# Two-layer graph network: edge attention, then relational message sums with GRU

A Trainium2 kernel in raw Bass, and a series of changes to it. Each change is traced through the code, then its result is given.

Node rows are normalised and projected window by window (49 windows of 128 rows); key/value and skip rows go to DRAM tables while queries stay in `qx`. Layer 0 walks 880 edge tiles in 55 groups of 16: gpsimd gathers key/value rows into a 20-slot `ring` through indices held in `iring`, the vector engine forms logits and running maxima, the scalar engine takes exponentials, and the tensor engine sums tiles into PSUM banks that are added into `acc`. After GELU, residuals and norms give `h2_tab`, layer 1 gathers its rows through the same ring, sums them per target together with relation counts, and applies a GRU. Every engine runs its own program, and counted semaphores order the shared buffers. If the edges are not in order of target, a counting sort runs first.

## The inputs

The reference program's inputs, by name, type and shape:

~~~text
x: float32 [6250, 256]
src: int32 [106250]
dst: int32 [106250]
edge_type_16: int32 [106250]
L0_gnn_Wq: float32 [256, 256]
L0_gnn_bq: float32 [256]
L0_gnn_Wk: float32 [256, 256]
L0_gnn_bk: float32 [256]
L0_gnn_Wv: float32 [256, 256]
L0_gnn_bv: float32 [256]
L0_gnn_Wskip: float32 [256, 256]
L0_gnn_bskip: float32 [256]
L0_gnn_gamma: float32 [256]
L0_gnn_beta: float32 [256]
L1_gnn_relvectors: float32 [16, 256]
L1_gnn_w_ih: float32 [768, 256]
L1_gnn_w_hh: float32 [768, 256]
L1_gnn_b_ih: float32 [768]
L1_gnn_b_hh: float32 [768]
~~~

## The kernel

This version passes the check below. Parts that the changes do not touch are left out, as marked.

~~~python
from contextlib import ExitStack
import concourse.bass as bass
from concourse import mybir
ALU = mybir.AluOpType
ACT = mybir.ActivationFunctionType
AX = mybir.AxisListType
F32 = mybir.dt.float32
BF16 = mybir.dt.bfloat16
I32 = mybir.dt.int32
P = 128
N = 6250
H = 256
HEADS = 8
D = H // HEADS
E = 106250
RELS = 16
NB = -(-N // P)
NLAST = N - (NB - 1) * P
NPAIR = NB // 2
NP = NB * P
BLOCKS = -(-E // P)
GROUP = P // HEADS
TILES = -(-(BLOCKS + NB - 1) // GROUP) * GROUP
GROUPS = TILES // GROUP
EROWS = TILES - NB + 1
EPAD = EROWS * P - E
KC = -(-TILES // P)
KROWS = KC * P
RING = 20
RCH = RING // 4
PAD_DST = 8000.0
BIG = 1e30
SCALE = 1.0 / float(D) ** 0.5
EPS = 1e-5
EF = 850
EP = E // EF
AW = H + RELS
LW = H + HEADS
def gnn_kernel(nc, x, src, dst, etype, wq, bq, wk, bk, wv, bv, wskip, bskip, gamma, beta,
               rel, w_ih, w_hh, b_ih, b_hh, out):
    ctx = ExitStack()
    with ctx:
        def sb(name, shape, dt=F32):
            return ctx.enter_context(nc.sbuf_tensor(name, shape, dt))
        def sem(name):
            return ctx.enter_context(nc.semaphore(name))
        def dram(name, shape, dt=F32):
            return nc.dram_tensor(name, shape, dt).ap()
# ... lines 49 to 62 left out
        MT = sb("MT", [P, GROUP * P])
# ... lines 64 to 96 left out
        bank = [ctx.enter_context(nc.psum_tensor(f"bank{i}", [P, 512], F32)) for i in range(8)]
        o = 0
        def carve(n):
            nonlocal o
            v = ring[:, o:o + n]
            o += n
            return v
# ... lines 104 to 133 left out
        def carve_a(n):
            nonlocal o
            v = av[:, o:o + n]
            o += n
            return v
# ... lines 139 to 179 left out
        S = {n: sem(n) for n in (
# ... lines 181 to 191 left out
        def pair(name):
            return [sem(f"{name}{u}") for u in range(2)]
# ... lines 194 to 206 left out
        s1 = [sem(f"s1_{v}") for v in range(4)]
        a1 = [sem(f"a1_{v}") for v in range(4)]
        def each_window(eng, step):
            with eng.Fori(0, NPAIR) as i:
                for u in range(2):
                    step(2 * i + u, i, u)
            step(NB - 1, NPAIR, 0)
        def win_rows(tab, n):
            return tab[bass.ds(n * P, P), :]
        def windows_of(eng, tiles):
            _, v = nc.values_load_multi_w_load_instructions(
                brow[0:1, bass.ds(tiles, 4)], [eng.engine], min_val=0, max_val=NB - 1,
                skip_runtime_bounds_check_because="windows are counts of at most NB - 1 thresholds")
            return list(v)
        block = ctx.enter_context(nc.Block())
        b_rz = [t[0:1, :, :].rearrange("p u n -> p (u n)") for t in (prod, pv)]
        SB = BLOCKS - 1
        SREST = E - SB * P
        def sort_loads(sp):
            def load(r, step, rows, both):
                sp.wait_ge(S["sort_step"], step)
                for a, given in enumerate((dst, src, etype)):
                    sp.dma_start(s_col[0:rows, a:a + 1], given[bass.ds(r * P, rows)].rearrange("(p a) -> p a", a=1), allow_slow_non_contiguous=True).then_inc(S["sort_ld"], 16)
                sp.dma_start(s_row[:, 0:rows], dst[bass.ds(r * P, rows)].rearrange("(a n) -> a n", a=1).to_broadcast([P, rows])).then_inc(S["sort_ld"], 16)
            for base in (0, BLOCKS):
                with sp.Fori(0, SB) as r:
                    load(r, r + base, P, base)
                load(SB, SB + base, SREST, base)
        def sort_vector(v):
# ... lines 236 to 238 left out
            def one_hots(k, rows):
                v.wait_ge(S["sort_ld"], 64 * (k + 1))
                q = 8 * k
                nc.vector.tensor_scalar(s_lo[0:rows, 0:1], s_col[0:rows, 0:1], P - 1, None, ALU.bitwise_and).then_inc(S["sort_oh"], 1)
                nc.vector.tensor_scalar(s_lo[0:rows, 1:2], s_col[0:rows, 0:1], 7, None, ALU.logical_shift_right).then_inc(S["sort_oh"], 1)
                nc.vector.tensor_scalar(s_lor[:, 0:rows], s_row[:, 0:rows], P - 1, None, ALU.bitwise_and).then_inc(S["sort_oh"], 1)
                v.wait_ge(S["sort_oh"], q + 3)
                nc.vector.tensor_copy(s_f[0:rows, 0:2], s_lo[0:rows, 0:2]).then_inc(S["sort_oh"], 1)
                v.wait_ge(S["sort_oh"], q + 4)
                nc.vector.tensor_scalar(s_ol[0:rows, :], iota_b[0:rows, :], s_f[0:rows, 0:1], None, ALU.is_equal).then_inc(S["sort_oh"], 1)
                nc.vector.tensor_scalar(s_oh[0:rows, :], iota_b[0:rows, 0:NB], s_f[0:rows, 1:2], None, ALU.is_equal).then_inc(S["sort_oh"], 1)
                nc.vector.tensor_scalar(s_olt[:, 0:rows], s_lor[:, 0:rows], iota_p[:, 0:1], None, ALU.is_equal).then_inc(S["sort_oh"], 1)
                nc.vector.tensor_copy(s_posf[0:rows, :], s_col[0:rows, 0:1]).then_inc(S["sort_oh"], 1)
            def count(k, rows):
                v.wait_ge(S["sort_cnt"], k + 1)
                nc.vector.tensor_tensor(s_base, s_base, bank[0][:, 0:NB], ALU.add).then_inc(S["sort_step"], 1)
            def pass0(k, rows):
                one_hots(k, rows)
                count(k, rows)
                v.wait_ge(S["sort_step"], k + 1)
# ... lines 259 to 290 left out
        def sort_tensor(pe):
            pe.wait_ge(S["sort_init"], 2)
            def counts(k, rows):
                pe.wait_ge(S["sort_oh"], 8 * (k + 1))
                pe.wait_ge(S["sort_step"], k)
                return nc.tensor.matmul(bank[0][:, 0:NB], s_ol[0:rows, :], s_oh[0:rows, :], start=True, stop=True)
            def pass0(k, rows):
                counts(k, rows).then_inc(S["sort_cnt"], 1)
            with pe.Fori(0, SB) as r:
                pass0(r, P)
            pass0(SB, SREST)
            pe.wait_ge(S["sort_step"], BLOCKS)
            nc.tensor.matmul(bank[1][:, 0:NB], ones[:, :], s_base, start=True, stop=True)
            nc.tensor.matmul(bank[2][:, 0:NB], s_triu, s_base, start=True, stop=True).then_inc(S["sort_hist"], 1)
            pe.wait_ge(S["sort_base"], 4)
            def pass1(k, rows):
                counts(k, rows)
                nc.tensor.matmul(bank[3][0:rows, 0:NB], s_olt[:, 0:rows], s_base, start=True, stop=True).then_inc(S["sort_cnt"], 1)
            with pe.Fori(0, SB) as r:
                pass1(r + BLOCKS, P)
            pass1(SB + BLOCKS, SREST)
        def sort_gpsimd(p):
            p.wait_ge(S["checked"], 2)
            nc.gpsimd.affine_select(out=s_tri, in_=ones[:, :], compare_op=ALU.is_gt, fill=0.0, base=0, pattern=[[-1, P]], channel_multiplier=1).then_inc(S["sort_tri"], 1)
            nc.gpsimd.affine_select(out=s_triu, in_=ones[:, :], compare_op=ALU.is_gt, fill=0.0, base=0, pattern=[[1, P]], channel_multiplier=-1).then_inc(S["sort_tri"], 1)
            def place(r, rows):
                p.wait_ge(S["sort_pos"], 5 * (r + 1))
                p.nop(nofuse=True)
                for a, tab in enumerate((e_dst, e_src, e_typ)):
                    p.indirect_dma_start(out=tab.rearrange("r e -> (r e)").rearrange("(n a) -> n a", a=1),
                                         out_offset=bass.IndirectOffsetOnAxis(ap=s_posi[0:rows, 0:1], axis=0),
                                         in_=s_col[0:rows, a:a + 1], in_offset=None).then_inc(S["sort_scat"], 16)
                p.wait_ge(S["sort_scat"], 48 * (r + 1))
            with p.Fori(0, SB) as r:
                place(r, P)
            place(SB, SREST)
            p.sem_inc(S["copied"], 48)
        def row_stats(v, rows, done, std_sem, norm_sem):
            with v.Fori(0, NB) as n:
                nc.vector.bn_stats(stats[:, n, :], rows(n)).then_inc(S["chain2"], 1)
            v.wait_ge(S["chain2"], NB)
            aggregate(v, done, std_sem, norm_sem)
        def aggregate(v, done, std_sem, norm_sem):
            nc.vector.tensor_tensor(mv[:, :, 0], stats[:, :, 1], stats[:, :, 4], ALU.add).then_inc(S[done], 1)
            nc.vector.tensor_tensor(mv[:, :, 1], stats[:, :, 2], stats[:, :, 5], ALU.add).then_inc(S[done], 1)
            nc.vector.tensor_tensor(std[:, :], stats[:, :, 1], stats[:, :, 4], ALU.subtract).then_inc(S[done], 1)
            v.wait_ge(S[done], 3)
            nc.vector.tensor_scalar(mv[:, :, 0], mv[:, :, 0], 0.5, None, ALU.mult).then_inc(S[done], 1)
            nc.vector.tensor_tensor(std[:, :], std[:, :], std[:, :], ALU.mult).then_inc(S[done], 1)
            v.wait_ge(S[done], 5)
            nc.vector.tensor_scalar(std[:, :], std[:, :], 0.25, None, ALU.mult).then_inc(S[done], 1)
            v.wait_ge(S[done], 6)
            nc.vector.scalar_tensor_tensor(mv[:, :, 1], mv[:, :, 1], 1.0 / H, std[:, :], ALU.mult, ALU.add).then_inc(S[done], 1)
            v.wait_ge(S[std_sem], 1)
            nc.vector.reciprocal(rstd[:, :], std[:, :]).then_inc(S[norm_sem], 1)
            v.wait_ge(S[norm_sem], 1)
            nc.vector.scalar_tensor_tensor(nmr[:, :], mv[:, :, 0], -1.0, rstd[:, :], ALU.mult, ALU.mult).then_inc(S[norm_sem], 1)
        @block.sync
        def _(sp):
            sp.dma_start(qx[:, 0:NB - 1, :], x[0:(NB - 1) * P, :].rearrange("(n p) h -> p n h", p=P)).then_inc(S["xload"], 16)
            sp.wait_ge(S["xpad"], 1)
            sp.dma_start(qx[0:NLAST, NB - 1, :], x[(NB - 1) * P:N, :]).then_inc(S["xload"], 16)
            for m, (w, b) in enumerate(((wk, bk), (wv, bv), (wq, bq), (wskip, bskip))):
                sp.dma_start(w0[:, :, m, :], w.rearrange("(c p) n -> p c n", p=P)).then_inc(S["wload"], 16)
# ... lines 355 to 373 left out
            sp.wait_ge(S["dlset"], 1)
            sp.dma_start(dlast[:, 0:KC - 1], e_dst[0:(KC - 1) * P, P - 1:P].rearrange("(c p) e -> p (c e)", p=P), allow_slow_non_contiguous=True).then_inc(S["ldlast"], 16)
            sp.dma_start(dlast[0:EROWS - (KC - 1) * P, KC - 1:KC], e_dst[(KC - 1) * P:EROWS, P - 1:P], allow_slow_non_contiguous=True).then_inc(S["ldlast"], 16)
            sp.wait_ge(S["winidx"], 1)
            sp.dma_start(b_tab, bki[:, :]).then_inc(S["bstored"], 16)
            sp.wait_ge(S["bstored"], 16)
            sp.dma_start(brow[0:1, :], b_tab.rearrange("p c -> (p c)").rearrange("(a n) -> a n", a=1)).then_inc(S["browld"], 16)
            def store_rows(n, i, u):
                sp.wait_ge(kvout, n + 1)
                sp.dma_start(win_rows(kv_tab, n), kv_st[:, u, :]).then_inc(kvst[u], 16)
                sp.wait_ge(skout[u], i + 1)
                sp.dma_start(win_rows(hs_tab, n), hs_st[:, u, :]).then_inc(hsst[u], 16)
            each_window(sp, store_rows)
            sp.wait_ge(S["bylist"], 5)
            sp.dma_start(dl_tab.rearrange("(p c) e -> p c e", c=KC), gdl).then_inc(S["listst"], 16)
            for h in range(HEADS):
                sp.dma_start(st_tab.rearrange("(p c h) e -> h p c e", c=KC, h=HEADS)[h], gstart).then_inc(S["listst"], 16)
            sp.wait_ge(S["listst"], 16 * (1 + HEADS))
            dl_rows = dl_tab.rearrange("(g t) e -> g (t e)", t=GROUP)
            with sp.Fori(0, GROUPS) as g:
                sp.wait_ge(S["mt_built"], 4 * g)
                sp.dma_start(dlb[:, :], dl_rows[bass.ds(g, 1), :].to_broadcast([P, GROUP * P])).then_inc(S["dlload"], 16)
                sp.wait_ge(S["scan_done"], g)
                sp.dma_start(sf[:, :], st_tab[bass.ds(g * P, P), :]).then_inc(S["sfload"], 16)
            sp.wait_ge(S["l0done"], 1)
            sp.dma_start(gam, gamma.rearrange("(a n) -> a n", a=1).to_broadcast([P, H])).then_inc(S["gload"], 16)
            sp.dma_start(bet, beta.rearrange("(a n) -> a n", a=1).to_broadcast([P, H])).then_inc(S["gload"], 16)
            def load_hs(n, i, u):
                sp.wait_ge(n_y[u], i)
                sp.dma_start(hs_ld[:, u, :], win_rows(hs_tab, n)).then_inc(n_ld[u], 16)
            each_window(sp, load_hs)
            with sp.Fori(0, NPAIR) as i:
                for u in range(2):
                    sp.wait_ge(x_1[u], i)
                    sp.dma_start(x_ld[:, u, :], win_rows(x, 2 * i + u)).then_inc(x_ldd[u], 16)
            sp.wait_ge(x_1[0], NPAIR)
            sp.dma_start(x_ld[0:NLAST, 0, :], x[(NB - 1) * P:N, :]).then_inc(x_ldd[0], 16)
            def store_h2(n, i, u):
                sp.wait_ge(h2_r, n + 1)
                sp.dma_start(win_rows(h2_tab, n), tmpa[:, u, :]).then_inc(h2_s[u], 16)
            each_window(sp, store_h2)
            sp.dma_start(wraw, w_ih.rearrange("(a p) k -> p a k", p=P)).then_inc(S["grw"], 16)
# ... lines 416 to 428 left out
            def load_h2(n, i, u):
                sp.wait_ge(u_st[u], 16 * i)
                sp.dma_start(h2_ld[:, u, :], win_rows(h2_tab, n)).then_inc(u_ld[u], 16)
            def store_out(n, i, u, rows=P):
                sp.wait_ge(u_o, n + 1)
                sp.dma_start(out[bass.ds(n * P, rows), :], nt[0:rows, u, :]).then_inc(u_st[u], 16)
# ... lines 435 to 444 left out
            sp.wait_ge(u_st[0], 16 * (NPAIR + 1))
            sp.wait_ge(u_st[1], 16 * NPAIR)
        @block.gpsimd
        def _(p):
            nc.gpsimd.memset(ones[:], 1.0).then_inc(S["const"], 1)
            nc.gpsimd.iota(iota_b[:, :], pattern=[[1, P]], base=0, channel_multiplier=0, allow_small_or_imprecise_dtypes=True).then_inc(S["const"], 1)
            nc.gpsimd.iota(iota_p[:, :], pattern=[[0, 1]], base=0, channel_multiplier=1, allow_small_or_imprecise_dtypes=True).then_inc(S["const"], 1)
            nc.gpsimd.iota(thr[:, :], pattern=[[P, 48]], base=P, channel_multiplier=0, allow_small_or_imprecise_dtypes=True).then_inc(S["const"], 1)
            nc.gpsimd.iota(iob[:, :], pattern=[[1, 48]], base=1, channel_multiplier=0, allow_small_or_imprecise_dtypes=True).then_inc(S["const"], 1)
            nc.gpsimd.iota(tidx[:, :], pattern=[[1, KC]], base=0, channel_multiplier=KC, allow_small_or_imprecise_dtypes=True).then_inc(S["const"], 1)
            p.wait_ge(S["const"], 6)
            nc.gpsimd.affine_select(out=ident[:, :], in_=ones[:, :], compare_op=ALU.is_equal, fill=0.0, base=0, pattern=[[-1, P]], channel_multiplier=1).then_inc(S["const"], 1)
            p.wait_ge(S["flagged"], 1)
            unordered = p.value_load(flagi[0:1, 0:1], min_val=0, max_val=1)
            with p.If(unordered > 0):
                sort_gpsimd(p)
            p.wait_ge(S["winidx"], 1)
            for c in range(KC):
                for a, tab in enumerate((e_dst, e_src, e_typ)):
                    p.indirect_dma_start(out=gi[a][:, c, :], out_offset=None, in_=tab,
                                         in_offset=bass.IndirectOffsetOnAxis(ap=rki[:, c:c + 1], axis=0)).then_inc(S["blocks"], 16)
            def gathers(tab, width, sems, done, before):
                def indices(first, i):
                    nc.gpsimd.tensor_copy(iring[:, 4 * i:4 * i + 4], scol[:, bass.ds(first, 4)]).then_inc(S["idx"], 1)
                def turn(it, wait_free):
                    for s in range(RING):
                        v = s % 4
                        if s >= 4 or wait_free:
                            p.wait_ge(sems[v], 16 * (it * RCH + s // 4))
                        if v == 0:
                            p.wait_ge(S["idx"], it * RCH + s // 4 + 1 + before)
                        if v == 3:
                            indices(it * RING + s + 1, (s // 4 + 1) % RCH)
                        if wait_free:
                            done(it, s)
                            p.nop(nofuse=True)
                        p.indirect_dma_start(out=ring[:, s * width:(s + 1) * width], out_offset=None, in_=tab,
                                             in_offset=bass.IndirectOffsetOnAxis(ap=iring[:, s:s + 1], axis=0)).then_inc(sems[v], 16)
                p.wait_ge(S["idx"], before)
                indices(0, 0)
                turn(0, False)
                with p.Fori(1, TILES // RING) as it:
                    turn(it, True)
                for v in range(4):
                    p.wait_ge(sems[v], 16 * TILES // 4)
            p.wait_ge(S["tposed"], 4 * KC)
            for u in range(2):
                p.wait_ge(kvst[u], 16 * (NPAIR + (u == 0)))
                p.wait_ge(hsst[u], 16 * (NPAIR + (u == 0)))
            gathers(kv_tab, 2 * H, gath, lambda it, s: p.wait_ge(S["pv_done"], it * RING + s + 1 - RING), 0)
            for u in range(2):
                p.wait_ge(h2_s[u], 16 * (NPAIR + (u == 0)))
            gathers(h2_tab, H, gath1, lambda it, s: p.wait_ge(s1[s % 4], it * RCH + s // 4 + 1 - RCH), TILES // 4 + 1)
        @block.scalar
        def _(act):
            act.wait_ge(S["epsset"], 1)
            act.wait_ge(S["mvdone"], 7)
            nc.scalar.activation(std[:, :], mv[:, :, 1], ACT.Sqrt, bias=eps_c[:, 0:1]).then_inc(S["stddone"], 1)
            act.wait_ge(S["normed"], 2)
            def norm_relu(n, i, u):
                act.wait_ge(hsst[u], 16 * i)
                nc.scalar.activation(hs_st[:, u, 0:H], qx[:, n, :], ACT.Relu, bias=nmr[:, bass.ds(n, 1)], scale=rstd[:, bass.ds(n, 1)]).then_inc(hrelu, 1)
            def move_hT(n, i, u):
                act.wait_ge(hTp, n + 1)
                act.wait_ge(proj[u], i)
                nc.scalar.copy(hT[:, u, :], bank[u][:, 0:H]).then_inc(hTs[u], 1)
            def both(n, i, u):
                norm_relu(n, i, u)
                move_hT(n, i, u)
            each_window(act, both)
            with act.Fori(0, GROUPS) as g:
                act.wait_ge(S["mdiff_ready"], g + 1)
                nc.scalar.activation(resc[:, :], mdiff[:, :], ACT.Exp, scale=SCALE).then_inc(S["resc_ready"], 1)
                act.wait_ge(S["d_ready"], g + 1)
                act.wait_ge(s_done[0], GROUP // 2 * g)
                act.wait_ge(s_done[1], GROUP // 2 * g)
                nc.scalar.activation(Pg[:, :, :], Dg[:, :, :], ACT.Exp, scale=SCALE).then_inc(S["p_ready"], 1)
            def gelu(n, i, u):
                act.wait_ge(n_agg, n + 1)
                nc.scalar.activation(tmpb[:, u, :], tmpa[:, u, :], ACT.Gelu).then_inc(n_gelu[u], 1)
            each_window(act, gelu)
            act.wait_ge(S["mvdone2"], 7)
            nc.scalar.activation(std[:, :], mv[:, :, 1], ACT.Sqrt, bias=eps_c[:, 0:1]).then_inc(S["std2"], 1)
            act.wait_ge(S["norm2"], 2)
            def norm_y(n, i, u):
                act.wait_ge(x_1[u], i)
                nc.scalar.activation(tmpa[:, u, :], acc[:, n, 0:H], ACT.Identity, bias=nmr[:, bass.ds(n, 1)], scale=rstd[:, bass.ds(n, 1)]).then_inc(x_z, 1)
            each_window(act, norm_y)
            act.wait_ge(S["mvdone3"], 7)
            nc.scalar.activation(std[:, :], mv[:, :, 1], ACT.Sqrt, bias=eps_c[:, 0:1]).then_inc(S["std3"], 1)
            act.wait_ge(S["norm3"], 2)
            def norm_h2(n, i, u):
                act.wait_ge(h2_s[u], 16 * i)
                nc.scalar.activation(tmpa[:, u, :], qx[:, n, :], ACT.Relu, bias=nmr[:, bass.ds(n, 1)], scale=rstd[:, bass.ds(n, 1)]).then_inc(h2_r, 1)
            each_window(act, norm_h2)
            def move_T(n, i, u):
                act.wait_ge(u_t[u], i)
                nc.scalar.copy(acc_st[:, u, :], acc[:, n, :]).then_inc(u_cp, 1)
                act.wait_ge(u_t[u], i + 1)
                act.wait_ge(u_g[u], i)
                nc.scalar.copy(aT[:, u, :], bank[u][:, :])
                nc.scalar.copy(cT[0:RELS, u, :], bank[6 + u][0:RELS, 0:P]).then_inc(u_ts[u], 1)
            def gates(n, i, u):
                act.wait_ge(u_g[u], i + 1)
                nc.scalar.activation(rzs[:, u, :], bank[2 + u][:, :], ACT.Sigmoid).then_inc(u_sg[u], 1)
                act.wait_ge(u_n[u], i + 1)
                act.wait_ge(u_st[u], 16 * i)
                nc.scalar.activation(nt[:, u, :], ng[:, u, :], ACT.Tanh).then_inc(u_tn[u], 1)
            def gru(n, i, u):
                move_T(n, i, u)
                gates(n, i, u)
            act.wait_ge(S["l1done"], 1)
            each_window(act, gru)
        @block.vector
        def _(v):
            nc.vector.memset(qx[96:P, NB - 1, :], 0.0).then_inc(S["xpad"], 1)
            nc.vector.memset(padi[0:1, 0, :], int(PAD_DST)).then_inc(S["padset"], 1)
            nc.vector.memset(padi[0:1, 1, :], 0).then_inc(S["padset"], 1)
            nc.vector.memset(dlast[:, :], int(PAD_DST)).then_inc(S["dlset"], 1)
            nc.vector.memset(flag[:, :], 0.0).then_inc(S["checked"], 1)
            nc.vector.memset(eps_c[:, :], EPS).then_inc(S["epsset"], 1)
# ... lines 566 to 570 left out
            v.wait_ge(S["order_sum"], 1)
            nc.vector.tensor_scalar(flagi[0:1, 0:1], bank[7][0:1, 0:1], 0.0, None, ALU.is_gt).then_inc(S["flagged"], 1)
            v.wait_ge(S["xload"], 32)
            row_stats(v, lambda n: qx[:, n, :], "mvdone", "stddone", "normed")
# ... lines 575 to 578 left out
            v.wait_ge(S["ldlast"], 32)
            v.wait_ge(S["const"], 7)
            nc.vector.tensor_copy(dlastf[:, :], dlast[:, :]).then_inc(S["winpos"], 1)
            v.wait_ge(S["winpos"], 1)
# ... lines 583 to 600 left out
            def evacuate(n, i, u):
                v.wait_ge(proj[u], i + 1)
                v.wait_ge(kvst[u], 16 * i)
                nc.vector.tensor_tensor(kv_st[:, u, :], bank[2 + u][:, :], bias0[:, 0:2, :].rearrange("p a n -> p (a n)"), ALU.add).then_inc(kvout, 1)
                nc.vector.tensor_tensor(qx[:, n, :], bank[4 + u][:, 0:H], bias0[:, 2, :], ALU.add)
                nc.vector.tensor_tensor(hs_st[:, u, H:2 * H], bank[4 + u][:, H:2 * H], bias0[:, 3, :], ALU.add).then_inc(skout[u], 1)
# ... lines 607 to 633 left out
            def ring_at(g, i, u):
                return ring[:, bass.ds(((4 * g + i) % RCH) * (4 * 2 * H) + u * 2 * H, 2 * H)]
            def build_MT(g, i):
                if i == 0:
                    v.wait_ge(S["dlload"], 16 * (g + 1))
                    v.wait_ge(S["cg_ready"], g)
                nc.vector.tensor_scalar(MT[:, i * 512:(i + 1) * 512], dlb[:, i * 512:(i + 1) * 512], iota_p[:, 0:1], None, ALU.is_equal).then_inc(S["mt_built"], 1)
            def logit_mul(g, j, at):
                u = j % 2
                v.wait_ge(gath[j % 4], 16 * (4 * g + j // 4 + 1))
                v.wait_ge(S["qg_ready"], GROUP * g + j + 1)
                v.wait_ge(red_done[u], 8 * g + j // 2)
                nc.vector.tensor_tensor(prod[:, u, :], at[:, 0:H], bank[u][:, 0:H], ALU.mult).then_inc(prod_done[u], 1)
            def logit_sum(g, j):
                u = j % 2
                v.wait_ge(prod_done[u], 8 * g + j // 2 + 1)
                nc.vector.tensor_reduce(Lg[:, j, :], prod[:, u, :].rearrange("p (h d) -> p h d", d=D), AX.X, ALU.add).then_inc(red_done[u], 1)
            def build_M(g, j):
                nc.vector.tensor_scalar(Mg[:, j, :], iota_b[:, :], dcol[:, bass.ds(g * GROUP + j, 1)], None, ALU.is_equal).then_inc(S["m_built"], 1)
            def weigh(g, j, at):
                u = j % 2
                if j == 0:
                    v.wait_ge(S["p_ready"], g + 1)
                v.wait_ge(s_done[u], 8 * g + j // 2)
                nc.vector.tensor_tensor(pv[:, u, :].rearrange("p (h d) -> p h d", d=D), at[:, H:2 * H].rearrange("p (h d) -> p h d", d=D),
                                        Pg[:, j, :].rearrange("p (h a) -> p h a", a=1).to_broadcast([P, HEADS, D]), ALU.mult).then_inc(S["pv_done"], 1)
            def add_sums(g, j, b):
                u = j % 2
                v.wait_ge(s_done[u], 8 * g + j // 2 + 1)
                if j:
                    v.wait_ge(acc_done[1 - u], 8 * g + (j + 1) // 2)
                else:
                    v.wait_ge(acc_done[1 - u], 8 * g)
                nc.vector.tensor_tensor(acc[:, b, 0:LW], acc[:, b, 0:LW], bank[2 + u][:, 0:LW], ALU.add).then_inc(acc_done[u], 1)
            def maxima(g):
                v.wait_ge(S["lt_ready"], g + 1)
                v.wait_ge(S["sfload"], 16 * (g + 1))
                nc.vector.tensor_tensor_scan(Fg[:, :], sf[:, :], bank[4][:, 0:P], -BIG, ALU.add, ALU.max).then_inc(S["scan_done"], 1)
                v.wait_ge(S["ft_ready"], g + 1)
                last = lastc[:, bass.ds(g * GROUP, GROUP)].rearrange("p (t a) -> p t a", a=1)
                nc.vector.tensor_tensor(r2[:, :, 0:HEADS], bank[5][:, 0:P].rearrange("p (t h) -> p t h", h=HEADS),
                                        last.to_broadcast([P, GROUP, HEADS]), ALU.mult).then_inc(S["r2_ready"], 1)
                nc.vector.tensor_copy(r2[:, :, HEADS:HEADS + 1], last).then_inc(S["r2_ready"], 1)
                bs = []
                for i in range(4):
# ... lines 679 to 681 left out
                base = (GROUP + 2) * g
                nc.vector.tensor_scalar(absent[:, :], mt[:, :, HEADS], 1.0, BIG, ALU.subtract, ALU.mult).then_inc(S["mupd"], 1)
                nc.vector.tensor_copy(mold[:, :], mrun[:, bs[0], :]).then_inc(S["mupd"], 1)
                for j in range(GROUP):
                    v.wait_ge(S["mupd"], base + 2 + j)
                    nc.vector.scalar_tensor_tensor(mrun[:, bs[j], :], mt[:, j, 0:HEADS], absent[:, j:j + 1], mrun[:, bs[j], :], ALU.add, ALU.max).then_inc(S["mupd"], 1)
                v.wait_ge(S["mupd"], base + 2 + GROUP)
                nc.vector.tensor_tensor(mdiff[:, :], mold[:, :], mrun[:, bs[0], :], ALU.subtract).then_inc(S["mdiff_ready"], 1)
                v.wait_ge(S["resc_ready"], g + 1)
                v.wait_ge(acc_done[0], 8 * g)
                v.wait_ge(acc_done[1], 8 * g)
                sums = acc[:, bs[0], :]
                nc.vector.tensor_tensor(sums[:, 0:H].rearrange("p (h d) -> p h d", d=D), sums[:, 0:H].rearrange("p (h d) -> p h d", d=D),
                                        resc[:, :].rearrange("p (h a) -> p h a", a=1).to_broadcast([P, HEADS, D]), ALU.mult).then_inc(S["acc_resc"], 1)
                nc.vector.tensor_tensor(sums[:, H:LW], sums[:, H:LW], resc[:, :], ALU.mult).then_inc(S["acc_resc"], 1)
                v.wait_ge(S["cg_ready"], g + 1)
                nc.vector.tensor_tensor(Dg[:, :, :], Lg[:, :, :], bank[7][:, 0:P].rearrange("p (t h) -> p t h", h=HEADS), ALU.subtract).then_inc(S["d_ready"], 1)
                v.wait_ge(S["acc_resc"], 2 * (g + 1))
                v.wait_ge(S["d_ready"], g + 1)
            def first_half(g):
                for j in range(GROUP):
                    if j % 4 == 0:
                        build_MT(g, j // 4)
                    logit_mul(g, j, ring_at(g, j // 4, j % 4))
                    logit_sum(g, j)
                    build_M(g, j)
                maxima(g)
# ... lines 709 to 727 left out
                    bs = windows_of(v, g * GROUP + j)
                weigh(g, j, ring_at(g, j // 4, j % 4))
                add_sums(g, j, bs[j % 4])
            v.wait_ge(acc_done[1], 8 * GROUPS)
            v.wait_ge(acc_done[0], 8 * GROUPS)
            nc.vector.tensor_scalar(acc[:, :, H:LW], acc[:, :, H:LW], 1e-30, None, ALU.max).then_inc(S["l0done"], 1)
            v.wait_ge(S["l0done"], 1)
            def attention_out(n, i, u):
# ... lines 736 to 739 left out
                nc.vector.tensor_tensor(tmpa[:, u, :].rearrange("p (h d) -> p h d", d=D), acc[:, n, 0:H].rearrange("p (h d) -> p h d", d=D),
                                        linv[:, u, :].rearrange("p (h a) -> p h a", a=1).to_broadcast([P, HEADS, D]), ALU.mult).then_inc(n_lin, 1)
                v.wait_ge(n_lin, 3 * n + 2)
                nc.vector.tensor_tensor(tmpa[:, u, :], tmpa[:, u, :], hs_ld[:, u, H:2 * H], ALU.add).then_inc(n_agg, 1)
                v.wait_ge(n_gelu[u], i + 1)
                nc.vector.tensor_tensor(acc[:, n, 0:H], hs_ld[:, u, 0:H], tmpb[:, u, :], ALU.add).then_inc(n_lin, 1)
                v.wait_ge(n_lin, 3 * n + 3)
                nc.vector.bn_stats(stats[:, n, :], acc[:, n, 0:H]).then_inc(n_y[u], 1)
            each_window(v, attention_out)
            v.wait_ge(n_y[0], NPAIR + 1)
            v.wait_ge(n_y[1], NPAIR)
            aggregate(v, "mvdone2", "std2", "norm2")
            v.wait_ge(S["gload"], 32)
            def residual(n, i, u, rows=P):
                v.wait_ge(x_z, n + 1)
                v.wait_ge(x_ldd[u], 16 * (i + 1))
                nc.vector.tensor_tensor(tmpb[:, u, :], tmpa[:, u, :], gam, ALU.mult).then_inc(n_lin, 1)
                k0 = 3 * NB + 3 * n
                v.wait_ge(n_lin, k0 + 1)
                nc.vector.tensor_tensor(tmpb[:, u, :], tmpb[:, u, :], bet, ALU.add).then_inc(n_lin, 1)
                v.wait_ge(n_lin, k0 + 2)
                nc.vector.tensor_tensor(qx[:, n, :], tmpb[:, u, :], x_ld[:, u, :], ALU.add).then_inc(n_lin, 1)
                v.wait_ge(n_lin, k0 + 3)
                nc.vector.bn_stats(stats[:, n, :], qx[:, n, :]).then_inc(x_1[u], 1)
# ... lines 764 to 780 left out
            v.wait_ge(S["brz"], 32)
            nc.vector.tensor_tensor(b_rz[0], b_rz[0], b_rz[1], ALU.add).then_inc(S["brzsum"], 1)
            def one_hots(t, c, w):
                v.wait_ge(s1[w], c)
                nc.vector.tensor_scalar(Mg[:, w, :], iota_b[:, :], dcol[:, bass.ds(t, 1)], None, ALU.is_equal)
                nc.vector.tensor_scalar(t1h[:, w, :], iota_b[:, 0:RELS], tcol[:, bass.ds(t, 1)], None, ALU.is_equal).then_inc(m1[w], 1)
            def add_msgs(c, w, b):
                v.wait_ge(s1[w], c + 1)
                if w:
                    v.wait_ge(a1[w - 1], c + 1)
                else:
                    v.wait_ge(a1[3], c)
                nc.vector.tensor_tensor(acc[:, b, :], acc[:, b, :], bank[w][:, 0:AW], ALU.add).then_inc(a1[w], 1)
            for w in range(4):
                one_hots(w, 0, w)
# ... lines 796 to 801 left out
            bs = windows_of(v, 4 * c)
            for w in range(4):
                add_msgs(c, w, bs[w])
            v.wait_ge(a1[3], c + 1)
            nc.vector.memset(flag[:, :], 0.0).then_inc(S["l1done"], 1)
            def gru(n, i, u):
                v.wait_ge(u_g[u], i + 1)
                v.wait_ge(u_sg[u], i + 1)
                v.wait_ge(u_ld[u], 16 * (i + 1))
                nc.vector.tensor_tensor(ng[:, u, :], rzs[:, u, 0:H], bank[4 + u][:, H:2 * H], ALU.mult).then_inc(u_lv, 1)
                v.wait_ge(u_lv, 4 * n + 1)
                nc.vector.tensor_tensor(ng[:, u, :], ng[:, u, :], bank[4 + u][:, 0:H], ALU.add).then_inc(u_n[u], 1)
                v.wait_ge(u_tn[u], i + 1)
                nc.vector.tensor_tensor(ng[:, u, :], h2_ld[:, u, :], nt[:, u, :], ALU.subtract).then_inc(u_lv, 1)
                v.wait_ge(u_lv, 4 * n + 2)
                nc.vector.tensor_tensor(ng[:, u, :], ng[:, u, :], rzs[:, u, H:2 * H], ALU.mult).then_inc(u_lv, 1)
                v.wait_ge(u_lv, 4 * n + 3)
                nc.vector.tensor_tensor(nt[:, u, :], nt[:, u, :], ng[:, u, :], ALU.add).then_inc(u_lv, 1)
                v.wait_ge(u_lv, 4 * n + 4)
                nc.vector.tensor_tensor(nt[:, u, :], nt[:, u, :], qx[:, n, :], ALU.add).then_inc(u_o, 1)
            each_window(v, gru)
        @block.tensor
        def _(pe):
            pe.wait_ge(S["const"], 7)
            pe.wait_ge(S["checked"], 2)
            nc.tensor.matmul(bank[7][:, 0:1], ones[:, :], flag[:, 0:1], start=True, stop=True).then_inc(S["order_sum"], 1)
            pe.wait_ge(S["flagged"], 1)
            unordered = pe.value_load(flagi[0:1, 0:1], min_val=0, max_val=1)
            with pe.If(unordered > 0):
                sort_tensor(pe)
            pe.wait_ge(S["winpos"], 2 + KC)
            nc.tensor.matmul(bank[7][:, 0:48], ones[:, :], nlast[:, :], start=True, stop=True).then_inc(S["lastcnt"], 1)
            pe.wait_ge(S["wload"], 128)
            def project(n, i, u):
                pe.wait_ge(hrelu, n + 1)
                pe.wait_ge(hTs[u], i)
                for c in range(2):
                    last = nc.tensor.transpose(bank[u][:, c * P:(c + 1) * P], hs_st[:, u, c * P:(c + 1) * P], ident[:, :])
                last.then_inc(hTp, 1)
                pe.wait_ge(hTs[u], i + 1)
                pe.wait_ge(skout[u], i)
                for m, b in ((0, bank[2 + u]), (2, bank[4 + u])):
                    for c in range(2):
                        last = nc.tensor.matmul(b[:, :], hT[:, u, c * P:(c + 1) * P], w0[:, c, m:m + 2, :].rearrange("p m n -> p (m n)"), start=c == 0, stop=c == 1)
                last.then_inc(proj[u], 1)
            each_window(pe, project)
            pe.wait_ge(S["bylist"], 5)
            k = 0
            for a in range(4):
# ... lines 851 to 857 left out
            def gather_q(g, j, b):
                u = j % 2
                if j % 4 == 0:
                    pe.wait_ge(S["mt_built"], 4 * g + j // 4 + 1)
                pe.wait_ge(prod_done[u], 8 * g + j // 2)
                nc.tensor.matmul(bank[u][:, 0:H], MT[:, j * P:(j + 1) * P], qx[:, b, :], start=True, stop=True).then_inc(S["qg_ready"], 1)
            def sum_tile(g, j):
                u = j % 2
                pe.wait_ge(S["pv_done"], GROUP * g + j + 1)
                pe.wait_ge(acc_done[u], 8 * g + j // 2)
                nc.tensor.matmul(bank[2 + u][:, 0:H], Mg[:, j, :], pv[:, u, :], start=True, stop=True)
                nc.tensor.matmul(bank[2 + u][:, H:LW], Mg[:, j, :], Pg[:, j, :], start=True, stop=True).then_inc(s_done[u], 1)
            def maxima(g, bs):
                pe.wait_ge(red_done[0], 8 * (g + 1))
# ... lines 872 to 885 left out
            def first_half(g, with_last):
                bs = []
                for j in range(GROUP):
                    if j % 4 == 0:
                        bs += windows_of(pe, g * GROUP + j)
                    gather_q(g, j, bs[j])
                    if with_last:
                        if j == 0:
                            pe.wait_ge(S["p_ready"], g)
                        sum_tile(g - 1, j)
                maxima(g, bs)
# ... lines 897 to 921 left out
            with pe.Fori(0, TILES // 4) as c:
                for w in range(4):
                    pe.wait_ge(m1[w], c + 1)
                    pe.wait_ge(gath1[w], 16 * (c + 1))
                    pe.wait_ge(a1[w], c)
                    nc.tensor.matmul(bank[w][:, 0:H], Mg[:, w, :], ring[:, bass.ds((c % RCH) * (4 * H) + w * H, H)], start=True, stop=True)
                    nc.tensor.matmul(bank[w][:, H:AW], Mg[:, w, :], t1h[:, w, :], start=True, stop=True).then_inc(s1[w], 1)
            pe.wait_ge(S["l1done"], 1)
            def gru(n, i, u):
                pe.wait_ge(u_cp, n + 1)
                pe.wait_ge(u_ld[u], 16 * (i + 1))
                pe.wait_ge(u_ts[u], i)
                for c in range(2):
                    nc.tensor.transpose(bank[u][:, c * P:(c + 1) * P], acc_st[:, u, c * P:(c + 1) * P], ident[:, :])
                for c in range(2):
                    nc.tensor.transpose(bank[u][:, (2 + c) * P:(3 + c) * P], h2_ld[:, u, c * P:(c + 1) * P], ident[:, :])
                nc.tensor.transpose(bank[6 + u][0:RELS, 0:P], acc_st[:, u, H:AW], ident[:, :]).then_inc(u_t[u], 1)
                pe.wait_ge(u_ts[u], i + 1)
                pe.wait_ge(u_sg[u], i)
                pe.wait_ge(u_n[u], i)
                at = [aT[:, u, c * P:(c + 1) * P] for c in range(4)]
                rz, new = bank[2 + u], bank[4 + u]
                for c in range(2):
                    nc.tensor.matmul(rz[:, :], at[c], wihT[:, c, 0:2 * H], start=c == 0, stop=False)
                for c in range(2):
                    nc.tensor.matmul(rz[:, :], at[2 + c], whhT[:, c, 0:2 * H], start=False, stop=False)
                nc.tensor.matmul(rz[:, :], cT[:, u, :], relw[:, 0:2 * H], start=False, stop=True)
                for c in range(2):
                    nc.tensor.matmul(new[:, 0:H], at[c], wihT[:, c, 2 * H:3 * H], start=c == 0, stop=False)
                nc.tensor.matmul(new[:, 0:H], cT[:, u, :], relw[:, 2 * H:3 * H], start=False, stop=True)
                for c in range(2):
                    nc.tensor.matmul(new[:, H:2 * H], at[2 + c], whhT[:, c, 2 * H:3 * H], start=c == 0, stop=False)
                nc.tensor.matmul(new[:, H:2 * H], cT[:, u, :], relw[:, 3 * H:4 * H], start=False, stop=True).then_inc(u_g[u], 1)
            pe.wait_ge(S["grb"], 48)
            each_window(pe, gru)
_INS = ['x', 'src', 'dst', 'edge_type_16', 'L0_gnn_Wq', 'L0_gnn_bq', 'L0_gnn_Wk', 'L0_gnn_bk', 'L0_gnn_Wv', 'L0_gnn_bv',
        'L0_gnn_Wskip', 'L0_gnn_bskip', 'L0_gnn_gamma', 'L0_gnn_beta', 'L1_gnn_relvectors', 'L1_gnn_w_ih', 'L1_gnn_w_hh',
        'L1_gnn_b_ih', 'L1_gnn_b_hh']
def kernel(**inputs):
# ... lines 961 to 965 left out
    for name in _INS:
        a = np.ascontiguousarray(inputs[name])
        arrays[f"in_{name}"] = a
        args.append(nc.dram_tensor(f"in_{name}", a.shape, mybir.dt.from_np(a.dtype), kind="ExternalInput").ap())
    out = nc.dram_tensor("out_x", (N, H), F32, kind="ExternalOutput").ap()
# ... lines 971 to 974 left out
~~~

## The check

Each version is built for the chip and then run in the instruction-level simulator with its race detector on. The run must end, and the outputs must be finite and agree with the reference within bounds. A version can fail by a data race (a PSUM bank conflict among them), a semaphore race, a deadlock, NaN or inf, wrong values, a read of memory that it has not written, or a refusal by the build. The simulator fills memory that was never written with NaN and refuses most reads of bytes that still belong to an earlier tile.

## Change 1, to the kernel above

~~~diff
--- before.py
+++ after.py
@@ -315,7 +315,6 @@
             nc.gpsimd.affine_select(out=s_triu, in_=ones[:, :], compare_op=ALU.is_gt, fill=0.0, base=0, pattern=[[1, P]], channel_multiplier=-1).then_inc(S["sort_tri"], 1)
             def place(r, rows):
                 p.wait_ge(S["sort_pos"], 5 * (r + 1))
-                p.nop(nofuse=True)
                 for a, tab in enumerate((e_dst, e_src, e_typ)):
                     p.indirect_dma_start(out=tab.rearrange("r e -> (r e)").rearrange("(n a) -> n a", a=1),
                                          out_offset=bass.IndirectOffsetOnAxis(ap=s_posi[0:rows, 0:1], axis=0),
@@ -390,11 +389,14 @@
                 sp.dma_start(st_tab.rearrange("(p c h) e -> h p c e", c=KC, h=HEADS)[h], gstart).then_inc(S["listst"], 16)
             sp.wait_ge(S["listst"], 16 * (1 + HEADS))
             dl_rows = dl_tab.rearrange("(g t) e -> g (t e)", t=GROUP)
-            with sp.Fori(0, GROUPS) as g:
+            def load_group(g):
                 sp.wait_ge(S["mt_built"], 4 * g)
                 sp.dma_start(dlb[:, :], dl_rows[bass.ds(g, 1), :].to_broadcast([P, GROUP * P])).then_inc(S["dlload"], 16)
                 sp.wait_ge(S["scan_done"], g)
                 sp.dma_start(sf[:, :], st_tab[bass.ds(g * P, P), :]).then_inc(S["sfload"], 16)
+            load_group(0)
+            with sp.Fori(1, GROUPS) as g:
+                load_group(g)
             sp.wait_ge(S["l0done"], 1)
             sp.dma_start(gam, gamma.rearrange("(a n) -> a n", a=1).to_broadcast([P, H])).then_inc(S["gload"], 16)
             sp.dma_start(bet, beta.rearrange("(a n) -> a n", a=1).to_broadcast([P, H])).then_inc(S["gload"], 16)
@@ -477,7 +479,7 @@
                             indices(it * RING + s + 1, (s // 4 + 1) % RCH)
                         if wait_free:
                             done(it, s)
-                            p.nop(nofuse=True)
+                            p.wait_ge(S["const"], 7)
                         p.indirect_dma_start(out=ring[:, s * width:(s + 1) * width], out_offset=None, in_=tab,
                                              in_offset=bass.IndirectOffsetOnAxis(ap=iring[:, s:s + 1], axis=0)).then_inc(sems[v], 16)
                 p.wait_ge(S["idx"], before)
~~~

The change peels group 0 of the `dlb` and `sf` loads out of the loop as `load_group(0)`, drops the `nop` in `place` and puts a wait on `S["const"]` in place of the one in `gathers`. Two things are to be checked: whether each gather into `ring` still starts only after the wait in `done`, and whether `load_group` loads every group once with unchanged `mt_built` and `scan_done` thresholds.

`turn` puts its waits and its DMA on the gpsimd queue, and the Trainium skill's page on DMA has such a wait held by the issuing sequencer before dispatch. In the first call `done` asks for `S["pv_done"]` at `it * RING + s + 1 - RING`. `weigh` raises that count once per tile, so turn 1, slot 0 asks for 1: the `weigh` of tile 0, the last reader of that slot. `S["const"]` gets seven raises, six ahead of `p.wait_ge(S["const"], 6)` and one from `ident`, so the added wait is met and takes away no order. In `place` the `sort_pos` wait still stands ahead of all three scatters.

`load_group(0)` asks for 0 on `mt_built` and `scan_done`, then the loop runs g = 1 to 54. `build_MT` raises `mt_built` four times per group and the scan raises `scan_done` once, so `4 * g` and `g` free `dlb` and `sf` exactly when group g - 1 has used them. The 55 loads bring `dlload` and `sfload` to 16 * 55, the values that `build_MT` and `maxima` ask for at g = 54.

Verdict: it passes the check.

Result: the version passed the check.

## Change 2, to the kernel above

~~~diff
--- before.py
+++ after.py
@@ -30,6 +30,7 @@
 RCH = RING // 4
 PAD_DST = 8000.0
 BIG = 1e30
+FREE = 1
 SCALE = 1.0 / float(D) ** 0.5
 EPS = 1e-5
 EF = 850
@@ -207,7 +208,9 @@
         s1 = [sem(f"s1_{v}") for v in range(4)]
         a1 = [sem(f"a1_{v}") for v in range(4)]
         def each_window(eng, step):
-            with eng.Fori(0, NPAIR) as i:
+            step(0, 0, 0)
+            step(1, 0, 1)
+            with eng.Fori(1, NPAIR) as i:
                 for u in range(2):
                     step(2 * i + u, i, u)
             step(NB - 1, NPAIR, 0)
@@ -315,7 +318,6 @@
             nc.gpsimd.affine_select(out=s_triu, in_=ones[:, :], compare_op=ALU.is_gt, fill=0.0, base=0, pattern=[[1, P]], channel_multiplier=-1).then_inc(S["sort_tri"], 1)
             def place(r, rows):
                 p.wait_ge(S["sort_pos"], 5 * (r + 1))
-                p.nop(nofuse=True)
                 for a, tab in enumerate((e_dst, e_src, e_typ)):
                     p.indirect_dma_start(out=tab.rearrange("r e -> (r e)").rearrange("(n a) -> n a", a=1),
                                          out_offset=bass.IndirectOffsetOnAxis(ap=s_posi[0:rows, 0:1], axis=0),
@@ -477,7 +479,7 @@
                             indices(it * RING + s + 1, (s // 4 + 1) % RCH)
                         if wait_free:
                             done(it, s)
-                            p.nop(nofuse=True)
+                            p.wait_ge(S["const"], 7)
                         p.indirect_dma_start(out=ring[:, s * width:(s + 1) * width], out_offset=None, in_=tab,
                                              in_offset=bass.IndirectOffsetOnAxis(ap=iring[:, s:s + 1], axis=0)).then_inc(sems[v], 16)
                 p.wait_ge(S["idx"], before)
~~~

The change peels the first two windows out of the loop in `each_window`, adds an unused constant `FREE`, drops the `nop` in `place` and replaces the one in `gathers` with a wait on `S["const"]`. Two things are to be checked: whether every `step` passed to `each_window` keeps its windows and semaphore counts with integer arguments, and whether each gather still follows its `done` wait.

`step(0, 0, 0)` and `step(1, 0, 1)` cover n = 0 and 1, the loop with i = 1 to 23 covers n = 2 to 47, and `step(NB - 1, NPAIR, 0)` covers 48. That makes 49 windows in rising order, 25 with u = 0 and 24 with u = 1. The closing call already hands integers to every `step`, so `bass.ds(n, 1)` and `qx[:, n, :]` accept them. At i = 0, `sp.wait_ge(n_y[u], i)` asks for 0 and `sp.wait_ge(skout[u], i + 1)` for 1, the first raise. The gpsimd waits of `16 * (NPAIR + (u == 0))`, 400 and 384, match 25 and 24 stores. Windows and counts hold.

In the second gather call `done` asks for `s1[s % 4]` at `it * RCH + s // 4 + 1 - RCH`. The tensor engine raises `s1[w]` once per c, on the matmul after the one that reads `ring`, and TensorE matmuls complete in order. Turn 1, slot 0 therefore asks `s1[0]` for 1, which the w = 0 matmuls of c = 0 raise. The `const` wait for 7 matches seven raises and follows `done` on the same queue, so the gather still comes last.

Verdict: it passes the check.

Result: the version passed the check.

## Change 3, to the kernel above

~~~diff
--- before.py
+++ after.py
@@ -315,7 +315,6 @@
             nc.gpsimd.affine_select(out=s_triu, in_=ones[:, :], compare_op=ALU.is_gt, fill=0.0, base=0, pattern=[[1, P]], channel_multiplier=-1).then_inc(S["sort_tri"], 1)
             def place(r, rows):
                 p.wait_ge(S["sort_pos"], 5 * (r + 1))
-                p.nop(nofuse=True)
                 for a, tab in enumerate((e_dst, e_src, e_typ)):
                     p.indirect_dma_start(out=tab.rearrange("r e -> (r e)").rearrange("(n a) -> n a", a=1),
                                          out_offset=bass.IndirectOffsetOnAxis(ap=s_posi[0:rows, 0:1], axis=0),
@@ -477,7 +476,7 @@
                             indices(it * RING + s + 1, (s // 4 + 1) % RCH)
                         if wait_free:
                             done(it, s)
-                            p.nop(nofuse=True)
+                            p.wait_ge(S["const"], 7)
                         p.indirect_dma_start(out=ring[:, s * width:(s + 1) * width], out_offset=None, in_=tab,
                                              in_offset=bass.IndirectOffsetOnAxis(ap=iring[:, s:s + 1], axis=0)).then_inc(sems[v], 16)
                 p.wait_ge(S["idx"], before)
@@ -485,8 +484,6 @@
                 turn(0, False)
                 with p.Fori(1, TILES // RING) as it:
                     turn(it, True)
-                for v in range(4):
-                    p.wait_ge(sems[v], 16 * TILES // 4)
             p.wait_ge(S["tposed"], 4 * KC)
             for u in range(2):
                 p.wait_ge(kvst[u], 16 * (NPAIR + (u == 0)))
~~~

The change removes the closing waits on `sems` from `gathers`, drops the `nop` in `place` and replaces the one in `gathers` with a wait on `S["const"]`. Two things are to be checked: whether the second `gathers` call rewrites `iring` and `ring` only after the first call's DMAs have landed and been consumed, and whether each indirect DMA still starts after the semaphore wait before it.

The first call makes 1 + 44 * 5 = 221 index copies, and the second call's `p.wait_ge(S["idx"], before)` asks for `TILES // 4 + 1` = 221, all of them. Tiles 876 to 879 are the gathers that `gathers` itself no longer waits for. Their `logit_mul` calls wait for `gath[j % 4]` at 16 * (4 * 54 + 3 + 1) = 16 * 220, the full total, and stand ahead of the `l0done` instruction in the vector program. The `weigh` of tile 879 reaches `l0done` through `pv_done`, `s_done` and `acc_done[1]` at 440. The sync queue takes `sp.wait_ge(S["l0done"], 1)` before any `store_h2`, and gpsimd waits for all 49 of those stores, `h2_s` at 400 and 384, before the second call. Reads of `iring`, landings in `ring` and its consumers are therefore over.

In `turn` the order on the queue is `done`, the `const` wait, which seven raises meet, then the DMA; in `place` it is the `sort_pos` wait, then three DMAs. The DMA page has semaphore waits resolved on the issuing sequencer before dispatch, so each DMA still starts after its wait.

Verdict: it passes the check.

Result: the version passed the check.

## Change 4, on top of change 3

~~~diff
--- before.py
+++ after.py
@@ -484,6 +484,8 @@
                 turn(0, False)
                 with p.Fori(1, TILES // RING) as it:
                     turn(it, True)
+                for v in range(4):
+                    p.wait_ge(sems[v], 16 * TILES // 4)
             p.wait_ge(S["tposed"], 4 * KC)
             for u in range(2):
                 p.wait_ge(kvst[u], 16 * (NPAIR + (u == 0)))
~~~

The change puts back, at the end of each `gathers` call, the four waits for `sems[v]` to reach `16 * TILES // 4`. Two things are to be checked: whether each `sems[v]` receives exactly that total from the call's DMAs without the consumers needing later gpsimd work, and whether the second call touches `iring` and `ring` only after the first call's accesses are complete.

A turn issues 20 DMAs, five for each v = `s % 4`, and there are 44 turns: `turn(0, False)` and 43 in the loop. Each `sems[v]` therefore gets 220 * 16 = 3520, and `16 * TILES // 4` is 14080 // 4 = 3520. The waits stand after the last issue. A raise comes from a DMA's own landing, and consumers such as `logit_mul` ask `gath[j % 4]` for at most 16 * 220, so all 880 gathers they need are already issued. Nothing here needs later gpsimd work. The second call counts on `gath1`, apart from `gath`.

The index copies of the first call number 1 + 44 * 5 = 221, and `p.wait_ge(S["idx"], before)` asks for `TILES // 4 + 1` = 221 ahead of the second `indices(0, 0)`. With `gath` full, every DMA has read its `iring` column and filled its slot. The readers of `ring` finish before `l0done`, which `acc_done` at 440 guards; the sync queue waits for `l0done` before `store_h2`, and gpsimd waits for those 49 stores in `h2_s`. The second call starts on free buffers.

Verdict: it passes the check.

Result: the version passed the check.

## Change 5, on top of change 4

~~~diff
--- before.py
+++ after.py
@@ -493,7 +493,7 @@
             gathers(kv_tab, 2 * H, gath, lambda it, s: p.wait_ge(S["pv_done"], it * RING + s + 1 - RING), 0)
             for u in range(2):
                 p.wait_ge(h2_s[u], 16 * (NPAIR + (u == 0)))
-            gathers(h2_tab, H, gath1, lambda it, s: p.wait_ge(s1[s % 4], it * RCH + s // 4 + 1 - RCH), TILES // 4 + 1)
+            gathers(h2_tab, H, gath1, lambda it, s: p.wait_ge(s1[s % 4], it * RCH + s // 4 + 1 - RCH), TILES // RING)
         @block.scalar
         def _(act):
             act.wait_ge(S["epsset"], 1)
~~~

The change lowers the `before` argument of the second `gathers` call from `TILES // 4 + 1` to `TILES // RING`. Two things are to be checked: whether each `S["idx"]` wait in `turn` still implies that the `iring` columns about to be read hold this call's indices, and whether the wait ahead of `indices(0, 0)` still covers the first call's last copy into `iring`.

The first call makes one opening copy and five in each of 44 turns, 221 raises of `S["idx"]`. The second call's first gather waits for `it * RCH + s // 4 + 1 + before`, now 0 + 0 + 1 + 44 = 45. The first call's last such wait already asked for 43 * 5 + 4 + 1 = 220, so 45 is met with this call's `indices(0, 0)` unfinished, and no wait orders the gather's read of its indices after that copy. Every threshold trails the true count by 177.

At turn 43, s = 19, the first call issues copy 221, `indices(880, 0)`, into `iring[:, 0:4]`, and waits on `S["idx"]` no more. The wait ahead of the next `indices(0, 0)` asks for only 44. The `sems` and `h2_s` waits count DMA completions, and no gather reads copy 221. The GPSIMD page says that the next Pool instruction is not held back until the one before it completes. The new copy writes the same four columns with nothing ordering it after copy 221. It stands ahead of the second call's first gather, so this race is met before that gather's unordered read.

Verdict: it fails with a data race.

Result: the version failed with a data race.

~~~text
RaceCondition: Single-core race (core 0)
WRITE(iring) without proper synchronization with prior op WRITE(iring) which is Pool instruction #1133, but this WRITE is only synchronized with Pool instructions through #1128.
Prior Instruction I-819 :  PL TensorCopy out=[dt.int32@iring_set:[[20, 128], [1, 4]]] in=[dt.int32@scol_set:R[Pool_tmp_824][[896, 128], [1, 4]]]  update:S[idx]++1
Current Instruction I-840 :  PL TensorCopy wait:S[idx]>=44 out=[dt.int32@iring_set:[[20, 128], [1, 4]]] in=[dt.int32@scol_set:[[896, 128], [1, 4]]]  update:S[idx]++1
~~~

## Change 6, on top of change 4

~~~diff
--- before.py
+++ after.py
@@ -479,7 +479,6 @@
                             p.wait_ge(S["const"], 7)
                         p.indirect_dma_start(out=ring[:, s * width:(s + 1) * width], out_offset=None, in_=tab,
                                              in_offset=bass.IndirectOffsetOnAxis(ap=iring[:, s:s + 1], axis=0)).then_inc(sems[v], 16)
-                p.wait_ge(S["idx"], before)
                 indices(0, 0)
                 turn(0, False)
                 with p.Fori(1, TILES // RING) as it:
~~~

The change removes the wait on `S["idx"]` for `before` that stood ahead of `indices(0, 0)` in `gathers`. Two things are to be checked: whether the second call's `indices(0, 0)` is ordered after the first call's last copy into the same columns of `iring`, and whether the remaining `S["idx"]` waits in `turn` guarantee finished index copies for every gather.

In turn 43 of the first call the wait at s = 16 asks `S["idx"]` for 43 * 5 + 4 + 1 = 220, every copy issued by then. At s = 19, `indices(it * RING + s + 1, (s // 4 + 1) % RCH)` issues copy 221 into `iring[:, 0:4]`. The next line to wait on `S["idx"]` now stands after the second call's `indices(0, 0)`, which writes the same four columns. The `sems` and `h2_s` waits between them count DMA completions, and no gather reads copy 221. Two writes of `iring` have no semaphore between them, which the race detector refuses. Program order on the gpsimd queue does not stand in for one: a Pool instruction is not held back until the one before it completes.

The second call's first wait in `turn` asks for 0 + 0 + 1 + 221 = 222, which needs copy 221 and the new copy both finished. Later thresholds rise by one per copy and equal the copies issued so far, so every gather reads finished indices. Only the write by `indices(0, 0)` is unordered.

Verdict: it fails with a data race.

Result: the version failed with a data race.

~~~text
RaceCondition: Single-core race (core 0)
WRITE(iring) without proper synchronization with prior op WRITE(iring) which is Pool instruction #1133, but this WRITE is only synchronized with Pool instructions through #1128.
Prior Instruction I-818 :  PL TensorCopy out=[dt.int32@iring_set:[[20, 128], [1, 4]]] in=[dt.int32@scol_set:R[Pool_tmp_823][[896, 128], [1, 4]]]  update:S[idx]++1
Current Instruction I-838 :  PL TensorCopy wait:S[h2_s1]>=384 out=[dt.int32@iring_set:[[20, 128], [1, 4]]] in=[dt.int32@scol_set:[[896, 128], [1, 4]]]  update:S[idx]++1
~~~
